# A change to a kernel

A Trainium2 kernel in raw Bass. Each change is traced through the code before it is run; then its result is given, and at the end why.

## The inputs

From the reference program:

~~~python
kernel_name = 'mk_vit_tower_cls_d1_tok_img1024_r4_911b40'
~~~

The reference program's inputs, by name, type and shape:

~~~text
x: float32 [32, 3, 256, 256]
cls_tok: float32 [1, 1, 256]
L0_tok_scharr: float32 [2, 1, 3, 3]
L0_attn_W1: float32 [256, 1024]
L0_attn_b1: float32 [1024]
L0_attn_W2: float32 [256, 256]
L0_attn_b2: float32 [256]
L0_attn_gamma: float32 [256]
L0_attn_beta: float32 [256]
L0_ffn_r1_w: float32 [128, 262]
L0_ffn_r1_b: float32 [128]
L0_ffn_r2_w: float32 [32, 128]
L0_ffn_w_up: float32 [32, 1024, 256]
L0_ffn_w_down: float32 [32, 256, 512]
L0_ffn_a_up: float32 [16, 256, 256]
L0_ffn_a_down: float32 [16, 256, 128]
~~~

## The kernel

This version passes the check below. Parts that the changes do not touch are left out, as marked.

~~~python
from contextlib import ExitStack
import numpy as np
import concourse.bass as bass
from concourse import mybir
P = 128
C3 = 3
D = 256
R = 256
S = R + 1
H = 16
DH = D // H
NE = 32
# ... lines 13 to 15 left out
AINTER = 128
NG = 16
SLOTS = 384
ROW = 260
LN_EPS = 1e-5
GRAY = (0.2989, 0.587, 0.114)
# ... lines 22 to 36 left out
CEM = CFI + 3
CIO = CEM + 96
CTN = CIO + 128
# ... lines 40 to 42 left out
NC_ = CRS + 1
def constants(nb):
# ... lines 45 to 75 left out
    c[:, CIO:CIO + 128] = np.arange(128)
# ... lines 77 to 80 left out
    for st in range(3):
        c[:, CFI + st] = nb * S + st * P + p
    return c
def build(nc, x, cls_rows, w1, b1uv, b1qk, w2, b2, gb, taps, r1w, r1s, r1b, r2w, wexp, consts, out,
          NB=32, CAP=321):
    f32, f32r, bf16, i32 = mybir.dt.float32, mybir.dt.float32r, mybir.dt.bfloat16, mybir.dt.int32
# ... lines 87 to 92 left out
    with ctx:
        names = set()
        def sb(name, shape, dt=f32):
            return ctx.enter_context(nc.sbuf_tensor(name, shape, dt))
        def sem(name):
            assert name not in names
            names.add(name)
            return ctx.enter_context(nc.semaphore(name))
# ... lines 101 to 105 left out
        cst = sb("cst", [P, NC_])
        ident = cst[:, CI:CI + 128]
# ... lines 108 to 111 left out
        slot_token = sb("slot_token", [P, 3 * NE], i32)
        pre_cls = sb("pre_cls", [P, P])
        ph1 = ExitStack()
        def s1(name, shape, dt=f32):
            return ph1.enter_context(nc.sbuf_tensor(name, shape, dt))
# ... lines 117 to 142 left out
        ps_av = [ctx.enter_context(nc.psum_tensor(f"ps_av{i}", [P, 512], f32)) for i in range(2)]
        ps_f = [ctx.enter_context(nc.psum_tensor(f"ps_f{i}", [P, 512], f32)) for i in range(2)]
        def wait(eng, s, value):
            if isinstance(value, int) and value <= 0:
                return
            eng.wait_ge(s, value)
        def mm3(o, lhs, rhs, first, last):
            lh, ll = lhs
            rh, rl = rhs
            nc.tensor.matmul(o, lh, rh, start=first, stop=False)
# ... lines 153 to 173 left out
        loaded, r1s_loaded, filled = sem("loaded"), sem("r1s_loaded"), sem("filled")
        su_dve, su_act, su_pool, su_pe = sem("su_dve"), sem("su_act"), sem("su_pool"), sem("su_pe")
        with nc.Block() as block:
            loads = [
                (cst[:, :], consts), (w1f, w1.rearrange("(k p) n -> p k n", p=P)), (w2f, w2.rearrange("(k p) n -> p k n", p=P)),
# ... lines 179 to 209 left out
            def _(dve):
# ... lines 211 to 219 left out
                nc.vector.tensor_copy(fill[:, :, ROW - 1].bitcast(i32), cst[:, CFI:CFI + 3])
# ... lines 221 to 223 left out
                link(nc.vector.tensor_scalar(clsn, clsf, mv["z"][:, 0, 0:1], rs["z"][:, 0:1], ALU.subtract, ALU.mult))
# ... lines 225 to 230 left out
                nc.vector.tensor_tensor(w1s[:, 1, :, :], w1f, w1s[:, 0, :, :].bitcast(f32), ALU.subtract)
                nc.vector.tensor_tensor(w2s[:, 1, :, :], w2g, w2s[:, 0, :, :].bitcast(f32), ALU.subtract)
                nc.vector.tensor_tensor(r1ws[:, 1, :, :], r1f, r1ws[:, 0, :, :].bitcast(f32), ALU.subtract)
                for dy in range(3):
                    for dx in range(3):
                        for o in range(2):
                            dst = bandf[0:96, dx, 64 * o:64 * o + 64]
                            shift = cst[0:96, CSH + 64 * dy:CSH + 64 * dy + 64]
# ... lines 239 to 245 left out
                nc.vector.tensor_tensor(band[:, 1, :, :], bandf[0:96], band[:, 0, :, :].bitcast(f32), ALU.subtract)
# ... lines 247 to 250 left out
                link(nc.vector.tensor_tensor(bias2[:, :], ps_av[0][:, 0:256], b2f, ALU.add))
                dve.wait_ge(su_act, 1)
                for m, src in enumerate((2, 0)):
                    for a in range(2):
                        last = nc.vector.tensor_scalar(kqf[:, m, a, :], cst[:, CMK + 128 * a:CMK + 128 * a + 128],
                                                       qkcf[:, src + a, 0:1], None, ALU.mult)
                dve.wait_ge(su_pool, 2)
                link(nc.vector.tensor_tensor(
                    vcf[0:96, :].rearrange("p (tl a x) -> p tl a x", tl=8, a=2)[:, :, :, 0:16],
                    cst[0:96, CMV:CMV + 512].rearrange("p (tl a x) -> p tl a x", tl=8, a=2)[:, :, :, 0:16],
# ... lines 261 to 264 left out
                nc.vector.tensor_tensor(kc[:, 1, :, :], kqf[:, 0, :, :], kc[:, 0, :, :].bitcast(f32), ALU.subtract)
                nc.vector.tensor_tensor(qc[:, 1, :, :], kqf[:, 1, :, :], qc[:, 0, :, :].bitcast(f32), ALU.subtract)
                vrow = vc[32:64, :, :].rearrange("p t c -> p (t c)")
                nc.vector.tensor_tensor(vrow, vcf[32:64, :], vrow.bitcast(f32), ALU.subtract)
                dve.wait_ge(r1s_loaded, 16)
                nc.vector.tensor_scalar(r1st[:, :], r1st[:, :], cst[0:96, CRS:CRS + 1], None, ALU.mult)
# ... lines 271 to 275 left out
            def _(pe):
# ... lines 277 to 288 left out
                for kt in range(2):
                    last = nc.tensor.matmul(ps_av[0][:, 0:256], betaf[:, kt, :], w2f[:, kt, :], start=kt == 0, stop=kt == 1)
                last.then_inc(su_pe, 1)
                pe.wait_ge(su_dve, 14)
                for a in range(2):
                    last = nc.tensor.matmul(ps_av[1][0:32, 0:16], qkcf[:, a, :], kqf[:, 0, a, 0:16], start=a == 0, stop=a == 1)
                last.then_inc(su_pe, 1)
            @block.scalar
            def _(act):
# ... lines 298 to 304 left out
                nc.scalar.activation(sccf[0:32, :], ps_av[1][0:32, 0:16], ACT.Silu).then_inc(su_act, 1)
# ... lines 306 to 337 left out
        x_loaded, gray_a, gray_sum, gray_hi, gray_split = (sem(n) for n in ("x_loaded", "gray_a", "gray_sum", "gray_hi", "gray_split"))
        halo_loaded, conv_done, abs_done, h0_done, h0b_done = (sem(n) for n in ("halo_loaded", "conv_done", "abs_done", "h0_done", "h0b_done"))
        stat_a, ve_a, rs_a, xn_done, xt_ps, xt_hi, xt_done = (sem(n) for n in ("stat_a", "ve_a", "rs_a", "xn_done", "xt_ps", "xt_hi", "xt_done"))
        qk_ps, qk_act, qk_hi, qk_lo, stacked, uv_ps, uv_sum, uv_act = (sem(n) for n in ("qk_ps", "qk_act", "qk_hi", "qk_lo", "stacked", "uv_ps", "uv_sum", "uv_act"))
        cls_ps, cls_act, cls_hi, cls_ready, scores, attn, av_ps, av_out = (sem(n) for n in ("cls_ps", "cls_act", "cls_hi", "cls_ready", "scores", "attn", "av_ps", "av_out"))
        va_done, va_sum, crow_done, crow_out, avt_ps, y_done = (sem(n) for n in ("va_done", "va_sum", "crow_done", "crow_out", "avt_ps", "y_done"))
        stat_z, ve_z, rs_z, z_done, zt_ps, zt_hi, zt_done, w2_ps, h2_done, h2_out = (sem(n) for n in ("stat_z", "ve_z", "rs_z", "z_done", "zt_ps", "zt_hi", "zt_done", "w2_ps", "h2_done", "h2_out"))
        stat_h, ve_h, rs_h, xf_done, xf_out, axf_done = (sem(n) for n in ("stat_h", "ve_h", "rs_h", "xf_done", "xf_out", "axf_done"))
        stat_x, mean_sq, var_sq, sq_root, st_done, xft_ps, xft_hi, xft_done, stt_done, r1_ps, pre_done = (sem(n) for n in ("stat_x", "mean_sq", "var_sq", "sq_root", "st_done", "xft_ps", "xft_hi", "xft_done", "stt_done", "r1_ps", "pre_done"))
        pre_out = sem("pre_out")
        bna, bnz, bnh, bnx = (sem(n) for n in ("bna", "bnz", "bnh", "bnx"))
        def has(m):
            return not isinstance(m, int) or 0 <= m < NB
# ... lines 351 to 363 left out
        def st_count(m):
            return av_count(m + 2, 1) if not isinstance(m, int) or m < NB - 2 else 4 * NB + m - (NB - 2) + 1
        UNITS = ["E", "A0", "D0", "D1", "B0", "B1", "B2", "D2", "A1", "B3", "D3", "G0", "B4", "D4"]
        LAG = {"E": 0, "G": -2, "D": -1, "B": 1, "A": 2}
        READ = {"E": (cls_act, 1, 1), "G0": (pre_done, 1, 1), "D0": (y_done, 2, 1), "D1": (y_done, 2, 2),
                "B0": (xt_done, 1, 1), "A0": (abs_done, 2, 1), "A1": (abs_done, 2, 2),
                "B1": (qk_act, 2, 1), "B2": (qk_act, 2, 2), "B3": (uv_sum, 2, 1), "B4": (uv_sum, 2, 2),
                "D2": (zt_done, 1, 1), "D3": (h2_done, 1, 1), "D4": (xft_done, 1, 1)}
# ... lines 372 to 388 left out
        def _(pe):
# ... lines 390 to 400 left out
            def transposes(n, unit, src, ready, value, done):
                pe.wait_ge(ready, value)
# ... lines 403 to 407 left out
                last.then_inc(done, 1)
# ... lines 409 to 426 left out
            def cls_scores(n, m):
# ... lines 428 to 430 left out
                for kind, st in ((0, kc), (1, qc)):
                    for a in range(2):
                        last = mm3(bank("E")[:, 256 * kind:256 * kind + 256], (st[:, 0, a, :], st[:, 1, a, :]),
# ... lines 434 to 444 left out
            def weighted(n, r, m, t):
# ... lines 446 to 454 left out
                o = ps_av[t % 2]
# ... lines 456 to 471 left out
            def body(n, r):
# ... lines 473 to 507 left out
                if has(e):
# ... lines 509 to 511 left out
                    for hf in range(2):
                        last = nc.tensor.transpose(ps_av[1][0:NST, 256 + 128 * hf:384 + 128 * hf], stats8[:, hf, :], ident)
# ... lines 514 to 551 left out
        def _(act):
            def body(n, r):
# ... lines 554 to 594 left out
                if has(gm):
                    act.wait_ge(x_loaded, 32 * (gm + 1))
                    wait(act, gray_split, gm)
                    nc.scalar.activation(g[:, :, :], xb[:, :, 0, :], ACT.Copy,
                                         scale=float(np.float32(GRAY[0]) / 2)).then_inc(gray_a, 1)
# ... lines 600 to 615 left out
                if has(e):
                    act.wait_ge(r1_ps, e + 1)
                    wait(act, pre_out, 16 * e)
                    nc.scalar.activation(pre[:, :], bank("G0")[:, 0:256], ACT.Copy).then_inc(pre_done, 1)
# ... lines 620 to 631 left out
        def _(dve):
# ... lines 633 to 642 left out
            def normalise(dst, src, k, done):
                nc.vector.tensor_scalar(dst[:, 0, :], src[:, 0, :], mv[k][:, 0, 0:1], rs[k][:, 0:1], ALU.subtract, ALU.mult)
                nc.vector.tensor_scalar(dst[:, 1, :], src[:, 1, :], mv[k][:, 1, 0:1], rs[k][:, 1:2], ALU.subtract,
                                        ALU.mult).then_inc(done, 1)
            def split_t(dst, src, m, hi, done):
                nc.vector.tensor_copy(dst[:, 0, :, :].rearrange("p k t -> p (k t)"), src).then_inc(hi, 1)
                dve.wait_ge(hi, m + 1)
                nc.vector.tensor_tensor(dst[:, 1, :, :].rearrange("p k t -> p (k t)"), src,
                                        dst[:, 0, :, :].rearrange("p k t -> p (k t)").bitcast(f32), ALU.subtract).then_inc(done, 1)
            def body(n, r):
                a, b, c, d, e, gm = n + 2, n + 1, n, n - 1, n - 2, n + 3
                if has(c):
# ... lines 655 to 658 left out
                    nc.vector.tensor_tensor(cls_s[64:96, :], clc[64:96, 0:256], cls_s[64:96, :].bitcast(f32),
                                            ALU.subtract).then_inc(cls_ready, 1)
# ... lines 661 to 679 left out
                if has(gm):
# ... lines 681 to 690 left out
                    nc.vector.tensor_tensor(ghl[:, 2:4, :], g[:, :, :], ghl[:, 0:2, :].bitcast(f32),
                                            ALU.subtract).then_inc(gray_split, 1)
                def av_read(t):
                    dve.wait_ge(av_ps, av_count(c, t))
                    if t == 0:
                        wait(dve, avt_ps, 2 * c)
                        wait(dve, va_sum, c)
                        nc.vector.tensor_tensor(
                            va[:, :, :].rearrange("p k (h d) -> p k h d", d=DH),
                            uv[r % 2][:, :, 256:512].rearrange("p k (h d) -> p k h d", d=DH),
                            ps_av[0][:, 256:288].rearrange("p (k h) -> p k h", k=2).unsqueeze(3).to_broadcast([P, 2, H, DH]),
                            ALU.mult).then_inc(va_done, 1)
                    nc.vector.tensor_copy(avs[:, t, :], ps_av[t % 2][:, 0:256]).then_inc(av_out, 1)
# ... lines 704 to 720 left out
                if has(e):
                    dve.wait_ge(av_ps, st_count(e))
                    nc.vector.tensor_copy(stt[0:NST, :], ps_av[1][0:NST, 256:512]).then_inc(stt_done, 1)
# ... lines 724 to 763 left out
                if has(c):
                    av_read(2)
                    wait(dve, crow_out, 16 * c)
                    nc.vector.tensor_copy(crow[0:1, :], ps_av[0][0:1, 256:512]).then_inc(crow_done, 1)
# ... lines 768 to 783 left out
        def _(pool):
            def rsqrt(k, ready, done, m):
                pool.wait_ge(ready, m + 1)
                nc.gpsimd.tensor_tensor(rs[k][:, :], ve[k][:, :], n05[:, 0:2], ALU.pow).then_inc(done, 1)
            def body(n, r):
# ... lines 789 to 796 left out
                if has(b):
                    for kind in range(2):
                        pool.wait_ge(qk_hi, 2 * b + kind + 1)
                        nc.gpsimd.tensor_tensor(qkl[:, 2 * kind:2 * kind + 2, :], qk[:, 2 * kind:2 * kind + 2, :],
                                                qkh[:, 2 * kind:2 * kind + 2, :].bitcast(f32), ALU.subtract).then_inc(qk_lo, 1)
# ... lines 802 to 816 left out
        def _(sp):
            def load_x(m):
                wait(sp, gray_split, m)
                for hf in range(2):
                    sp.dma_start(xb[:, hf, :, :], x[bass.ds(m, 1), :, hf * 128:hf * 128 + 128, :].rearrange(
                        "o c p w -> p (o c) w")).then_inc(x_loaded, 16)
            def body(n, r):
                a, b, c, d, e, gm = n + 2, n + 1, n, n - 1, n - 2, n + 3
                if isinstance(n, int) and n == -3:
                    load_x(0)
                nx = n + 4
                if has(nx) and (not isinstance(nx, int) or nx > 0):
                    load_x(nx)
                if has(b):
                    for kind, (dst, slots) in enumerate(((qs, "hhl"), (ks, "hlh"))):
                        sp.wait_ge(qk_hi, 2 * b + kind + 1)
                        sp.wait_ge(qk_lo, 2 * b + kind + 1)
                        for a2 in range(2):
                            for s, part in enumerate(slots):
# ... lines 836 to 838 left out
                                sp.dma_start(o.bitcast(f32), (qkh if part == "h" else qkl)[:, 2 * kind + a2, :].bitcast(f32)).then_inc(stacked, 16)
# ... lines 840 to 849 left out
                if has(d):
                    sp.wait_ge(h2_done, d + 1)
                    for hf in range(2):
                        sp.dma_start(out[bass.ds(d * S + 1 + 128 * hf, 128), :], h2[:, hf, :]).then_inc(h2_out, 16)
                    sp.wait_ge(xf_done, d + 1)
                    for hf in range(2):
                        sp.dma_start(token_rows[bass.ds(2 * d * P + hf * P, P), 0:D], xf[:, hf, :]).then_inc(xf_out, 16)
                if has(e):
                    sp.wait_ge(pre_done, e + 1)
                    sp.dma_start(pre_dram[bass.ds(e, 1), :, :].rearrange("o p t -> (o p) t"), pre[:, :]).then_inc(pre_out, 16)
                if has(c):
                    sp.wait_ge(crow_done, c + 1)
                    sp.dma_start(cls_av[bass.ds(c, 1), :], crow[0:1, :]).then_inc(crow_out, 16)
# ... lines 863 to 878 left out
        NQ = NT + 1
        hid = [at_all[:, 0:2].rearrange("p i a k q -> p (i a k q)"), at_all[:, 2:4].rearrange("p i a k q -> p (i a k q)"),
               h0b_all[:, :, :, :].rearrange("p i a q -> p (i a q)"), uv_all[:, :, :, :].rearrange("p i a q -> p (i a q)")]
        hid_load = [sem(f"hid_load{c}") for c in range(4)]
        hid_act = sem("hid_act")
# ... lines 884 to 887 left out
        cls_load, ct_dve, ct_pe, ct_pool, ct_act, cls_var, cls_out = (sem(n) for n in ("cls_load", "ct_dve", "ct_pe", "ct_pool", "ct_act", "cls_var", "cls_out"))
# ... lines 889 to 904 left out
        def _(dve):
# ... lines 906 to 917 left out
            link(nc.vector.tensor_scalar(z[B, 0, :], y[B, 0, :], mv["z"][B, 0, 0:1], rs["z"][B, 0:1], ALU.subtract, ALU.mult), Z_)
# ... lines 919 to 921 left out
            link(nc.vector.tensor_tensor(zt[:, 1, :, 0:128], zps, zt[:, 0, :, 0:128].bitcast(f32), ALU.subtract), ZT_)
# ... lines 923 to 927 left out
            link(nc.vector.tensor_scalar(xf[B, 0, :], h2[B, 0, :], mv["h"][B, 0, 0:1], rs["h"][B, 0:1], ALU.subtract, ALU.mult), XF_)
# ... lines 929 to 944 left out
            nc.vector.tensor_tensor(xft[:, 1, :, 0:128], zps, xft[:, 0, :, 0:128].bitcast(f32), ALU.subtract)
            link(nc.vector.tensor_copy(stt[0:NST, 0:128], ps_av[0][0:NST, 0:128]), XT_)
# ... lines 947 to 972 left out
        def _(pe):
# ... lines 974 to 993 left out
            nc.tensor.transpose(ps_av[0][0:NST, 0:128], stats8[:, 0, :], ident).then_inc(ct_pe, 1)
# ... lines 995 to 1001 left out
            nc.tensor.matmul(ps_av[1][:, 0:NE], pre_cls[:, :], r2w_sb[:, :], start=True, stop=True)
        classes.close()
        ph1.close()
        WAU = 2 * 2 * INTER
        WDN = WAU + 2 * 2 * AINTER
        WCOL = WDN + 5 * D
        WMID = WDN // 2
        raw_stack = ExitStack()
        raw = [raw_stack.enter_context(nc.sbuf_tensor(f"raw{i}", [P, WCOL], f32)) for i in range(2)]
        up_load = [sem("up_load0"), sem("up_load1")]
        down_load = [sem("down_load0"), sem("down_load1")]
        router = ExitStack()
        def s2(name, shape, dt=f32):
            return router.enter_context(nc.sbuf_tensor(name, shape, dt))
        prob = s2("prob", [P, NQ, NE])
        work = s2("work", [P, NQ, NE])
        first = s2("first", [P, NQ, NE])
# ... lines 1019 to 1027 left out
        slot_i = [s2(f"slot_i{k}", [P, NQ], i32) for k in range(2)]
        hi_i = [s2(f"hi_i{k}", [P, NQ], i32) for k in range(2)]
        lo_i = [s2(f"lo_i{k}", [P, NQ], i32) for k in range(2)]
# ... lines 1031 to 1043 left out
        cut = s2("cut", [P, 1], i32)
        cand = s2("cand", [P, 1], i32)
        bitf = s2("bitf", [P, 1])
        biti = s2("biti", [P, 1], i32)
        base = s2("base", [P, 1], i32)
# ... lines 1049 to 1051 left out
        takei = s2("takei", [P, 1], i32)
# ... lines 1053 to 1055 left out
        banks = [ps_av[0], ps_av[1], ps_f[0], ps_f[1]]
        iota_m = cst[:, CIE:CIE + NE].unsqueeze(1).to_broadcast([P, NQ, NE])
# ... lines 1058 to 1063 left out
        rt_act, rt_pe, rt_dve, rt_pool, sign_done, signs, meta_out = (sem(n) for n in ("rt_act", "rt_pe", "rt_dve", "rt_pool", "sign_done", "signs", "meta_out"))
# ... lines 1065 to 1077 left out
        def _(sp):
            for m in range(2):
                sp.dma_start(raw[m][:, 0:WDN], wexp[m, :, 0:WDN]).then_inc(up_load[m], 16)
            sp.dma_start(raw[0][:, WDN:WCOL], wexp[0, :, WDN:WCOL]).then_inc(down_load[0], 16)
# ... lines 1082 to 1087 left out
        def _(act):
            act.wait_ge(rt_dve, D_LOG)
            nc.scalar.activation(prob[:, :, :], work[:, :, :], ACT.Exp).then_inc(rt_act, 1)
            def sign(b):
                act.wait_ge(rt_dve, b * PER + D_SEA)
                nc.scalar.activation(sgn[:, :], score_e[:, SCV:CH], ACT.Sign, bias=cand[:, 0:1].bitcast(f32), scale=-1.0).then_inc(sign_done, 1)
                act.wait_ge(sign_done, b + 1)
                nc.scalar.activation(above[:, SCV:CH], sgn[:, :], ACT.Sign, bias=halves[:, 0:1], scale=-1.0,
# ... lines 1096 to 1100 left out
            for k in range(2):
                act.wait_ge(rt_dve, D_HOT + 2 * k + 1)
                nc.scalar.activation(hi_p[k][:, :, :], at_hi[k][:, :, :], ACT.Copy, scale=cst[:, CP1:CP1 + 1]).then_inc(rt_act, 1)
        @block.tensor
        def _(pe):
# ... lines 1106 to 1111 left out
            nc.tensor.matmul(ps_s[0][:, 0, 0, 0:JN], clsk[0:32, :], cst[0:32, CTJ:CTJ + JN], start=True, stop=True).then_inc(rt_pe, 1)
            def total(b):
                pe.wait_ge(rt_dve, b * PER + (D_SEA + 1))
                nc.tensor.matmul(ps_s[1][:, 0, 0, 0:1], cst[:, CBE:CBE + 128], cnt[:, 0:1], start=True, stop=False)
                pe.wait_ge(signs, b + 1)
                nc.tensor.matmul(ps_s[1][:, 0, 0, 0:1], cst[:, CBH:CBH + 128], cnt_act[:, 0:1], start=False, stop=True).then_inc(rt_pe, 1)
# ... lines 1118 to 1122 left out
            nc.tensor.matmul(ps_s[1][:, 0, 0, 0:1], cst[:, CBE:CBE + 128], cnt[:, 1:2], start=True, stop=True)
            nc.tensor.matmul(ps_s[1][:, 0, 0, 1:2], cst[:, CLE:CLE + 128], cnt[:, 2:3], start=True, stop=True).then_inc(rt_pe, 1)
            pe.wait_ge(rt_dve, D_SEL)
            nc.tensor.matmul(ps_s[1][:, 0, 0, 2:3], cst[:, CLE:CLE + 128], cnt[:, 3:4], start=True, stop=True).then_inc(rt_pe, 1)
# ... lines 1127 to 1131 left out
            nc.tensor.matmul(ps_av[0][0:NB, 0:NE], clsk[:, 0:NB], cst[:, CBE:CBE + NE], start=True, stop=True).then_inc(rt_pe, 1)
            for k in range(2):
                pe.wait_ge(rt_dve, D_HOT + 2 * k + 2)
                for half, (rhs, ready, count) in enumerate(((hi_p[k], rt_act, 2 + k), (hi_t[k], rt_pool, k + 1))):
                    pe.wait_ge(ready, count)
# ... lines 1137 to 1141 left out
        def _(dve):
# ... lines 1143 to 1151 left out
            link(nc.vector.tensor_reduce(top[:, NT:NQ], ps_av[1][:, 0:NE], AX.X, ALU.max))
            for k, n in groups:
                nc.vector.tensor_tensor(work[:, 32 * k:32 * k + n, :], tiles(k, n),
                                        top[:, 32 * k:32 * k + n].unsqueeze(2).to_broadcast([P, n, NE]), ALU.subtract)
            link(nc.vector.tensor_tensor(work[:, NT, :], ps_av[1][:, 0:NE], top[:, NT:NQ].to_broadcast([P, NE]), ALU.subtract), D_LOG)
# ... lines 1157 to 1161 left out
            link(nc.vector.tensor_tensor(work[:, :, :], prob[:, :, :], wide(v1), ALU.is_equal))
            link(nc.vector.tensor_tensor(work[:, :, :], work[:, :, :], iota_m, ALU.mult))
            link(nc.vector.tensor_reduce(e0m[:, :], work[:, :, :], AX.X, ALU.min))
            link(nc.vector.tensor_tensor(first[:, :, :], iota_m, wide(e0m), ALU.is_equal))
            link(nc.vector.scalar_tensor_tensor(flat(score_t), flat(first), -2.0, flat(prob), ALU.mult, ALU.add))
            link(nc.vector.tensor_reduce(v2[:, :], score_t[:, :, :], AX.X, ALU.max))
            link(nc.vector.tensor_tensor(work[:, :, :], score_t[:, :, :], wide(v2), ALU.is_equal))
            link(nc.vector.tensor_tensor(work[:, :, :], work[:, :, :], iota_m, ALU.mult))
            link(nc.vector.tensor_reduce(e1m[:, :], work[:, :, :], AX.X, ALU.min))
            link(nc.vector.tensor_tensor(second[:, :, :], iota_m, wide(e1m), ALU.is_equal))
            link(nc.vector.tensor_tensor(work[:, :, :], first[:, :, :], second[:, :, :], ALU.add))
# ... lines 1173 to 1176 left out
            nc.vector.tensor_copy(meta[:, :, 3].bitcast(i32), cst[:, CTI:CTI + NQ])
# ... lines 1178 to 1180 left out
            link(nc.vector.tensor_tensor(clsk[0:32, :].rearrange("p (c e) -> p c e", c=4),
                                         score_t[0:32, NT, :].unsqueeze(1).to_broadcast([32, 4, NE]),
                                         cst[0:32, CTK:CTK + 4].unsqueeze(2).to_broadcast([32, 4, NE]), ALU.mult), D_SE)
# ... lines 1184 to 1212 left out
            link(nc.vector.tensor_scalar(level[:, :], score_e[:, :], cut[:, 0:1].bitcast(f32), None, ALU.is_equal, ALU.add,
# ... lines 1214 to 1221 left out
            link(nc.vector.tensor_copy(lim[:, 2:3], ps_s[1][:, 0, 0, 2:3]))
            link(nc.vector.tensor_tensor_scan(rank[:, :], above[:, :], above[:, :], lim[:, 2:3], ALU.add, ALU.bypass))
            link(nc.vector.scalar_tensor_tensor(level[:, :], rank[:, :], cst[:, CSB:CSB + 1], above[:, :], ALU.add, ALU.mult))
            link(nc.vector.tensor_tensor(clsk[:, 0:NB].rearrange("p (c j) -> p c j", c=4),
                                         level[:, :].rearrange("p (j s) -> p j s", s=S)[:, :, 0].unsqueeze(1).to_broadcast([P, 4, JN]),
                                         cst[:, CTM:CTM + NB].rearrange("p (c j) -> p c j", c=4), ALU.mult), D_V)
            dve.wait_ge(rt_pe, P_V)
            for onehot, wk in ((first, work), (second, prob)):
                for g_, n in groups:
                    nc.vector.tensor_tensor(wk[:, 32 * g_:32 * g_ + n, :], tiles(g_, n), onehot[:, 32 * g_:32 * g_ + n, :], ALU.mult)
                last = nc.vector.tensor_tensor(wk[0:NB, NT, :], ps_av[0][0:NB, 0:NE], onehot[0:NB, NT, :], ALU.mult)
            link(last)
            for k, wk in enumerate((work, prob)):
                nc.vector.tensor_reduce(slot_f[k][:, 0:NT], wk[:, 0:NT, :], AX.X, ALU.add)
                last = nc.vector.tensor_reduce(v1[0:NB, k:k + 1], wk[0:NB, NT, :], AX.X, ALU.add)
            link(last)
            for k in range(2):
                nc.vector.tensor_scalar(slot_f[k][:, 0:NT], slot_f[k][:, 0:NT], float(OOB), None, ALU.add)
                last = nc.vector.tensor_scalar(slot_f[k][0:NB, NT:NQ], v1[0:NB, k:k + 1], float(OOB), None, ALU.add)
            link(last)
            for k in range(2):
                last = nc.vector.tensor_copy(slot_i[k][:, :], slot_f[k][:, :])
            link(last)
            for k in range(2):
                nc.vector.tensor_scalar(hi_i[k][:, :], slot_i[k][:, :], 7, None, ALU.arith_shift_right)
                last = nc.vector.tensor_scalar(lo_i[k][:, :], slot_i[k][:, :], P - 1, None, ALU.bitwise_and)
            link(last)
            for k in range(2):
                nc.vector.tensor_copy(slot_hi[k][:, :], hi_i[k][:, :])
                last = nc.vector.tensor_copy(slot_lo[k][:, :], lo_i[k][:, :])
            link(last, D_HOT)
            for k in range(2):
                link(nc.vector.tensor_tensor(at_hi[k][:, :, :], cst[:, CIO:CIO + 3 * NE].unsqueeze(1).to_broadcast([P, NQ, 3 * NE]),
                                             slot_hi[k][:, :].unsqueeze(2).to_broadcast([P, NQ, 3 * NE]), ALU.is_equal))
                link(nc.vector.tensor_tensor(at_lo[k][:, :, :], cst[:, CIO:CIO + P].unsqueeze(1).to_broadcast([P, NQ, P]),
                                             slot_lo[k][:, :].unsqueeze(2).to_broadcast([P, NQ, P]), ALU.is_equal))
            dve.wait_ge(rt_pe, P_INV)
            nc.vector.tensor_scalar(vacant[:, :], ps_f[0][:, 0:3 * NE], 0.0, None, ALU.is_equal)
            link(nc.vector.tensor_scalar(source[:, :], ps_f[1][:, 0:3 * NE], float(P), -1.0, ALU.mult, ALU.add))
            nc.vector.tensor_tensor(vacant[:, :], vacant[:, :], cst[:, CEM:CEM + 3 * NE], ALU.mult)
            link(nc.vector.tensor_tensor(source[:, :], source[:, :], ps_f[0][:, 0:3 * NE], ALU.add))
            link(nc.vector.tensor_tensor(slot_token[:, :], source[:, :], vacant[:, :], ALU.add))
        @block.gpsimd
        def _(pool):
            for k in range(2):
                pool.wait_ge(rt_dve, D_HOT + 2 * k + 1)
                nc.gpsimd.tensor_tensor(hi_t[k][:, :, :], at_hi[k][:, :, :],
                                        cst[:, CTN:CTN + NQ].unsqueeze(2).to_broadcast([P, NQ, 3 * NE]), ALU.mult).then_inc(rt_pool, 1)
        block_stack.close()
        router.close()
        CW = CAP + CAP % 2
        slot_tiles = [(s0, min(P, CW - s0)) for s0 in range(0, CW, P)]
        ST = len(slot_tiles)
        experts = ExitStack()
        def s3(name, shape, dt=f32):
            return experts.enter_context(nc.sbuf_tensor(name, shape, dt))
        whi = [s3(f"whi{i}", [P, WCOL], f32r) for i in range(2)]
        wlo = [s3(f"wlo{i}", [P, WCOL], f32r) for i in range(2)]
        xe = [s3(f"xe{i}", [P, ST, ROW]) for i in range(2)]
        xet = [s3(f"xet{i}", [P, 2, 2, CW], f32r) for i in range(2)]
        hs = [s3(f"hs{i}", [P, 2, 5, CW], f32r) for i in range(2)]
        sg = [s3(f"sg{i}", [P, CW]) for i in range(2)]
        hm = [s3(f"hm{i}", [P, CW]) for i in range(2)]
        ye = [s3(f"ye{i}", [P, ST, D]) for i in range(2)]
        weight = [s3(f"weight{i}", [P, ST]) for i in range(2)]
        is0 = [s3(f"is0{i}", [P, ST]) for i in range(2)]
        wd = [s3(f"wd{i}", [P, ST]) for i in range(2)]
# ... lines 1289 to 1300 stand in the diff
            for n in range(-1, 4):
                body(n, n % 2)
            with eng.Fori(0, (NE - 8) // 2) as i:
                for k in range(2):
                    body(i * 2 + (4 + k), k)
            for n in range(NE - 4, NE + 1):
                body(n, n % 2)
        block_stack = ExitStack()
        block = block_stack.enter_context(nc.Block())
        def load_count(m, r, per):
            return (m // 2 + 1) * per if isinstance(m, int) else (m + (2 - r)) * (per // 2)
        @block.sync
# ... lines 1313 to 1323 stand in the diff
                    load_down(n + 1, 1 - r)
                load_up(n + 3, 1 - r)
            expert_steps(sp, body)
        @block.tensor
# ... lines 1328 to 1335 stand in the diff
                for part in range(2):
                    for kt in range(2):
                        if j < 4:
                            col = kt * 1024 + part * INTER + j * 128
                        else:
                            col = WAU + kt * 2 * AINTER + part * AINTER
                        last = mm3(ps_s[b][:, part, :, :].rearrange("p k q -> p (k q)")[:, 0:CW],
                                   (whi[r][:, col:col + 128], wlo[r][:, col:col + 128]),
# ... lines 1344 to 1352 stand in the diff
                        col = WDN + j * D
                        last = mm3(ps_av[(ST * r + st) % 2][0:w, 0:D], (hs[r][:, 0, j, s0:s0 + w], hs[r][:, 1, j, s0:s0 + w]),
                                   (whi[r][:, col:col + D], wlo[r][:, col:col + D]), j == 0, j == 4)
                    last.then_inc(down_ps, 1)
            def body(n, r):
                if there(n):
                    up(n, r, 0)
                    up(n, r, 1)
                if there(n + 1):
                    pe.wait_ge(xe_load[1 - r], load_count(n + 1, 1 - r, 16 * ST))
                    wait(pe, xet_done, n + 1)
                    for kt in range(2):
                        for st, (s0, w) in enumerate(slot_tiles):
                            last = nc.tensor.transpose(ps_f[kt][:, s0:s0 + w], xe[1 - r][0:w, st, kt * 128:kt * 128 + 128], ident[0:w, 0:w])
                    last.then_inc(xet_ps, 1)
                if there(n - 1):
                    down(n - 1, 1 - r)
# ... lines 1370 to 1376 stand in the diff
        def _(act):
            def gate(n, r, j):
                act.wait_ge(up_ps, 5 * n + j + 1)
# ... lines 1380 to 1416 stand in the diff
            def hidden(n, r, j):
                b = (5 * r + j) % 2
                dve.wait_ge(gate_act, 5 * n + j + 1)
                wait(dve, down_ps, ST * (n - 1))
                o = ps_s[b][:, 1, :, :].rearrange("p k q -> p (k q)")[:, 0:CW]
                wait(dve, h_lo, 5 * n + j - 1)
                if j < 4:
# ... lines 1424 to 1448 stand in the diff
                if there(n):
                    hidden(n, r, 0)
                    hidden(n, r, 1)
                if there(n + 1):
                    dve.wait_ge(xet_ps, n + 2)
                    for kt in range(2):
                        last = nc.vector.tensor_copy(xet[1 - r][:, 0, kt, :], ps_f[kt][:, 0:CW])
                    last.then_inc(xet_hi, 1)
                    dve.wait_ge(xet_hi, n + 2)
# ... lines 1458 to 1476 stand in the diff
        def _(pool):
            last_row = pool.to_reg(NTOK + SLOTS - 1)
            last_token = pool.to_reg(NQ * P + SLOTS - 1)
            def carry(count):
                wait(pool, carried, count)
                nc.gpsimd.tensor_tensor(spare[:, :], ident[0:1, 0:1], ident[0:1, 0:1], ALU.add).then_inc(carried, 1)
            def adds_before(n):
                return max(0, n) if isinstance(n, int) else n
# ... lines 1485 to 1493 stand in the diff
                wait(pool, tok_ready, m - 1)
                carry(m if isinstance(m, int) and m < 2 else m + ST * adds_before(m - 2))
                for st in range(ST):
                    nc.gpsimd.indirect_dma_start(
                        out=xe[r][:, st, :], out_offset=None, in_=token_rows,
                        in_offset=bass.IndirectOffsetOnAxis(ap=which[r][:, st:st + 1], axis=0),
                        bounds_check=last_token, oob_is_err=True).then_inc(xe_load[r], 16)
            def body(n, r):
# ... lines 1502 to 1512 stand in the diff
                    for st, (s0, w) in enumerate(slot_tiles):
                        pool.wait_ge(ye_done, ST * (n - 1) + st + 1)
                        carry(ST * (n - 1) + st + gathers_before(n))
                        nc.gpsimd.indirect_dma_start(
                            out=out, out_offset=bass.IndirectOffsetOnAxis(ap=tok[1 - r][0:w, st:st + 1], axis=0),
                            in_=ye[1 - r][0:w, st, :], in_offset=None, bounds_check=last_row, oob_is_err=True,
                            compute_op=ALU.add).then_inc(added, 16)
                if there(n + 2) and (not isinstance(n, int) or n >= 0):
                    gather(n + 2, r)
            expert_steps(pool, body)
            pool.wait_ge(added, 16 * ST * NE)
        block_stack.close()
        experts.close()
        raw_stack.close()
def layouts(x, cls_tok, scharr, W1, b1, W2, b2, gamma, beta, r1_w, r1_b, r2_w, w_up, w_down, a_up, a_down):
    def by_lane(t):
        return t.reshape(t.shape[:-1] + (2, H // 2, DH)).swapaxes(-1, -2).reshape(t.shape[:-1] + (D,))
    def spread(t):
        return np.broadcast_to(t.reshape(1, -1), (P, t.size))
    def k_tiles(t):
        e, o, i = t.shape
        return t.transpose(0, 2, 1).reshape(e, i // P, P, o).transpose(0, 2, 1, 3).reshape(e, P, i // P * o)
    def two(t):
        return np.repeat(t, NE // NG, 0)
    arrays = dict(
        x=x, cls_rows=spread(cls_tok),
        w1=np.concatenate([W1[:, 0:2 * D], by_lane(W1[:, 2 * D:3 * D]), by_lane(W1[:, 3 * D:4 * D])], 1),
        b1uv=spread(b1[0:2 * D]),
        b1qk=np.concatenate([by_lane(b1[2 * D:3 * D]), by_lane(b1[3 * D:4 * D])]).reshape(4, P).T,
        w2=W2, b2=spread(b2),
        gb=np.concatenate([gamma.reshape(2, P).T, beta.reshape(2, P).T], 1),
        taps=spread(scharr), r1w=r1_w.T[0:D], r1s=r1_w.T[D:], r1b=r1_b.reshape(HID, 1), r2w=r2_w.T,
        wexp=np.concatenate([k_tiles(w_up), two(k_tiles(a_up)), k_tiles(w_down), two(k_tiles(a_down))], 2),
        consts=constants(x.shape[0]))
    return {k: np.ascontiguousarray(v) for k, v in arrays.items()}
def kernel(x, cls_tok, L0_tok_scharr, L0_attn_W1, L0_attn_b1, L0_attn_W2, L0_attn_b2, L0_attn_gamma, L0_attn_beta,
           L0_ffn_r1_w, L0_ffn_r1_b, L0_ffn_r2_w, L0_ffn_w_up, L0_ffn_w_down, L0_ffn_a_up, L0_ffn_a_down):
    import concourse.bacc as bacc
    from concourse.bass_utils import run_bass_kernel_spmd
    given = (x, cls_tok, L0_tok_scharr, L0_attn_W1, L0_attn_b1, L0_attn_W2, L0_attn_b2, L0_attn_gamma, L0_attn_beta,
             L0_ffn_r1_w, L0_ffn_r1_b, L0_ffn_r2_w, L0_ffn_w_up, L0_ffn_w_down, L0_ffn_a_up, L0_ffn_a_down)
    laid = layouts(*[np.asarray(t) for t in given])
    nb = laid["x"].shape[0]
    nc = bacc.Bacc("TRN2", target_bir_lowering=False, num_devices=1)
    arrays, args = {}, []
    for name, a in laid.items():
        arrays[f"in_{name}"] = a
        args.append(nc.dram_tensor(f"in_{name}", a.shape, mybir.dt.from_np(a.dtype), kind="ExternalInput").ap())
    args.append(nc.dram_tensor("out_rows", [nb * S + SLOTS, D], mybir.dt.float32, kind="ExternalOutput").ap())
    build(nc, *args, NB=nb, CAP=int(CAP_FACTOR * nb * S / NE))
    r = run_bass_kernel_spmd(nc, [arrays], core_ids=[0])
    return r.results[0]["out_rows"][0:nb * S].reshape(nb, S, D)
~~~

## The check

Each version is built for the chip and then run in the instruction-level simulator with its race detector on. The run must end, and the outputs must be finite and agree with the reference within bounds. A version can fail by a data race, a semaphore race, a deadlock, NaN or inf, wrong values, a read of memory that it has not written, or a refusal by the build. The simulator fills memory that was never written with NaN and refuses most reads of bytes that still belong to an earlier tile.

## Change 1, to the kernel above

~~~diff
--- before.py
+++ after.py
@@ -1289,12 +1289,15 @@
         which = [s3(f"which{i}", [P, ST], i32) for i in range(2)]
         tok = [s3(f"tok{i}", [P, ST], i32) for i in range(2)]
         spare = s3("spare_pool", [1, 1])
-        enum = s3("enum", [P, 1])
         xe_load = [sem("xe_load0"), sem("xe_load1")]
         w_hi_up, w_hi_dn, w_lo_up, w_lo_dn, xet_ps, xet_hi, xet_done = (sem(n) for n in ("w_hi_up", "w_hi_dn", "w_lo_up", "w_lo_dn", "xet_ps", "xet_hi", "xet_done"))
         up_ps, gate_act, h_done, h_hi, h_lo, down_ps, ye_done = (sem(n) for n in ("up_ps", "gate_act", "h_done", "h_hi", "h_lo", "down_ps", "ye_done"))
-        is_first, w_diff, w_part, w_ready, tok_ready, added = (sem(n) for n in ("is_first", "w_diff", "w_part", "w_ready", "tok_ready", "added"))
-        enum_set, carried, which_ready = sem("enum_set"), sem("carried"), sem("which_ready")
+        w_part, w_ready, tok_ready, added = (sem(n) for n in ("w_part", "w_ready", "tok_ready", "added"))
+        carried, which_ready = sem("carried"), sem("which_ready")
+        UPP, DNP = 4, 2
+        WPC = WDN // UPP
+        up_piece = [(WPC * i, WPC * i + WPC) for i in range(UPP)]
+        dn_piece = [(WDN + 640 * i, WDN + 640 * i + 640) for i in range(DNP)]
         def there(m):
             return not isinstance(m, int) or 0 <= m < NE
         def expert_steps(eng, body):
@@ -1313,11 +1316,11 @@
         def _(sp):
             def load_up(m, r):
                 if there(m):
-                    wait(sp, w_lo_up, 2 * (m - 1))
+                    wait(sp, w_lo_up, UPP * (m - 1))
                     sp.dma_start(raw[r][:, 0:WDN], wexp[bass.ds(m, 1), :, 0:WDN].rearrange("o p w -> (o p) w")).then_inc(up_load[r], 16)
             def load_down(m, r):
                 if there(m):
-                    wait(sp, w_lo_dn, m - 1)
+                    wait(sp, w_lo_dn, DNP * (m - 1))
                     sp.dma_start(raw[r][:, WDN:WCOL], wexp[bass.ds(m, 1), :, WDN:WCOL].rearrange("o p w -> (o p) w")).then_inc(down_load[r], 16)
             def body(n, r):
                 if not isinstance(n, int) or n >= 0:
@@ -1328,8 +1331,8 @@
         def _(pe):
             def up(n, r, j):
                 if j == 0:
-                    pe.wait_ge(w_hi_up, 2 * n + 2)
-                    pe.wait_ge(w_lo_up, 2 * n + 2)
+                    pe.wait_ge(w_hi_up, UPP * (n + 1))
+                    pe.wait_ge(w_lo_up, UPP * (n + 1))
                     pe.wait_ge(xet_done, n + 1)
                 b = (5 * r + j) % 2
                 wait(pe, h_done, 5 * n + j - 1)
@@ -1344,9 +1347,10 @@
                                    (xet[r][:, 0, kt, :], xet[r][:, 1, kt, :]), kt == 0, kt == 1)
                 last.then_inc(up_ps, 1)
             def down(m, r):
+                pe.wait_ge(h_hi, 5 * m + 5)
                 pe.wait_ge(h_lo, 5 * m + 5)
-                pe.wait_ge(w_hi_dn, m + 1)
-                pe.wait_ge(w_lo_dn, m + 1)
+                pe.wait_ge(w_hi_dn, DNP * (m + 1))
+                pe.wait_ge(w_lo_dn, DNP * (m + 1))
                 for st, (s0, w) in enumerate(slot_tiles):
                     wait(pe, ye_done, ST * m + st - 1)
                     for j in range(5):
@@ -1370,7 +1374,6 @@
                 if there(n):
                     up(n, r, 2)
                     up(n, r, 3)
-                if there(n):
                     up(n, r, 4)
             expert_steps(pe, body)
         @block.scalar
@@ -1380,37 +1383,66 @@
                 wait(act, h_done, 5 * n + j - 1)
                 b = (5 * r + j) % 2
                 nc.scalar.activation(sg[b][:, :], ps_s[b][:, 0, :, :].rearrange("p k q -> p (k q)")[:, 0:CW], ACT.Silu).then_inc(gate_act, 1)
-            def split(m, r, part):
+            def hidden_hi(n, r, j):
+                act.wait_ge(h_done, 5 * n + j + 1)
+                wait(act, down_ps, ST * (n - 1))
+                nc.scalar.activation(hs[r][:, 0, j, :], hm[(5 * r + j) % 2][:, :], ACT.Copy).then_inc(h_hi, 1)
+            def split_up(m, r, k):
                 if not there(m):
                     return
-                if part == 0:
+                if k == 0:
                     act.wait_ge(up_load[r], load_count(m, r, 16))
                     wait(act, up_ps, 5 * (m - 1))
-                if part == 2:
+                lo, hi = up_piece[k]
+                nc.scalar.activation(whi[r][:, lo:hi], raw[r][:, lo:hi], ACT.Copy).then_inc(w_hi_up, 1)
+            def split_down(m, r, k):
+                if not there(m):
+                    return
+                if k == 0:
                     act.wait_ge(down_load[r], load_count(m, r, 16))
                     wait(act, down_ps, ST * (m - 1))
-                lo, hi = ((0, WMID), (WMID, WDN), (WDN, WCOL))[part]
-                nc.scalar.activation(whi[r][:, lo:hi], raw[r][:, lo:hi], ACT.Copy).then_inc(w_hi_dn if part == 2 else w_hi_up, 1)
+                lo, hi = dn_piece[k]
+                nc.scalar.activation(whi[r][:, lo:hi], raw[r][:, lo:hi], ACT.Copy).then_inc(w_hi_dn, 1)
+            def weigh(m, r, st):
+                if not there(m):
+                    return
+                if st == 0:
+                    act.wait_ge(w_ready, m + 1)
+                    wait(act, added, 16 * ST * (m - 1))
+                w = slot_tiles[st][1]
+                act.wait_ge(down_ps, ST * m + st + 1)
+                nc.scalar.activation(ye[r][0:w, st, :], ps_av[(ST * r + st) % 2][0:w, 0:D], ACT.Copy,
+                                     scale=weight[r][0:w, st:st + 1]).then_inc(ye_done, 1)
+            def rows_of(m, r):
+                first = 3 * m if isinstance(m, int) else bass.ds(3 * m, ST)
+                places = slot_token[:, first:first + ST] if isinstance(m, int) else slot_token[:, first]
+                nc.scalar.activation(which[r][:, :], places, ACT.Copy).then_inc(which_ready, 1)
             def body(n, r):
-                split(n + 1, 1 - r, 0)
+                if isinstance(n, int) and n == -1:
+                    rows_of(0, 0)
+                    rows_of(1, 1)
                 if there(n):
-                    gate(n, r, 0)
-                split(n + 1, 1 - r, 1)
+                    for j in range(2):
+                        gate(n, r, j)
+                        hidden_hi(n, r, j)
+                split_up(n + 1, 1 - r, 0)
+                split_up(n + 1, 1 - r, 1)
+                weigh(n - 1, 1 - r, 0)
+                split_up(n + 1, 1 - r, 2)
+                split_up(n + 1, 1 - r, 3)
+                weigh(n - 1, 1 - r, 1)
+                split_down(n, r, 0)
+                weigh(n - 1, 1 - r, 2)
+                split_down(n, r, 1)
                 if there(n):
-                    gate(n, r, 1)
-                split(n, r, 2)
-                if there(n - 1):
-                    act.wait_ge(w_ready, n)
-                    wait(act, added, 16 * ST * (n - 2))
-                    for st, (s0, w) in enumerate(slot_tiles):
-                        act.wait_ge(down_ps, ST * (n - 1) + st + 1)
-                        nc.scalar.activation(ye[1 - r][0:w, st, :], ps_av[(ST * (1 - r) + st) % 2][0:w, 0:D], ACT.Copy,
-                                             scale=weight[1 - r][0:w, st:st + 1]).then_inc(ye_done, 1)
-                if there(n):
-                    gate(n, r, 2)
-                if there(n):
-                    gate(n, r, 3)
-                    gate(n, r, 4)
+                    for j in range(2, 5):
+                        gate(n, r, j)
+                        hidden_hi(n, r, j)
+                    wait(act, added, 16 * ST * (n - 1))
+                    act.wait_ge(xe_load[r], load_count(n, r, 16 * ST))
+                    nc.scalar.activation(tok[r][:, :], xe[r][:, :, D + 3].bitcast(i32), ACT.Copy).then_inc(tok_ready, 1)
+                if there(n + 2) and (not isinstance(n, int) or n >= 0):
+                    rows_of(n + 2, r)
             expert_steps(act, body)
         @block.vector
         def _(dve):
@@ -1424,25 +1456,18 @@
                     nc.vector.tensor_tensor(hm[b][:, :], o, sg[b][:, :], ALU.mult).then_inc(h_done, 1)
                 else:
                     nc.vector.scalar_tensor_tensor(hm[b][:, :], o, 0.05, sg[b][:, :], ALU.mult, ALU.mult).then_inc(h_done, 1)
-                dve.wait_ge(h_done, 5 * n + j + 1)
-                nc.vector.tensor_copy(hs[r][:, 0, j, :], hm[b][:, :]).then_inc(h_hi, 1)
                 dve.wait_ge(h_hi, 5 * n + j + 1)
                 nc.vector.tensor_tensor(hs[r][:, 1, j, :], hm[b][:, :], hs[r][:, 0, j, :].bitcast(f32), ALU.subtract).then_inc(h_lo, 1)
+            def split_lo(piece, done, ready, count, r):
+                lo, hi = piece
+                dve.wait_ge(ready, count)
+                nc.vector.tensor_tensor(wlo[r][:, lo:hi], raw[r][:, lo:hi], whi[r][:, lo:hi].bitcast(f32), ALU.subtract).then_inc(done, 1)
             def row_weight(m, r):
                 dve.wait_ge(xe_load[r], load_count(m, r, 16 * ST))
-                if not isinstance(m, int) or m > 0:
-                    wait(dve, w_ready, m)
-                    nc.vector.tensor_scalar(enum[:, :], enum[:, :], 1.0, None, ALU.add).then_inc(enum_set, 1)
-                else:
-                    nc.vector.memset(enum[:, :], 0.0).then_inc(enum_set, 1)
-                dve.wait_ge(enum_set, m + 1)
                 wait(dve, ye_done, ST * (m - 1))
-                nc.vector.tensor_scalar(is0[r][:, :], xe[r][:, :, D + 2], enum[:, 0:1], None, ALU.is_equal).then_inc(is_first, 1)
-                dve.wait_ge(is_first, m + 1)
-                nc.vector.tensor_scalar(wd[r][:, :], is0[r][:, :], -1.0, 1.0, ALU.mult, ALU.add).then_inc(w_diff, 1)
-                dve.wait_ge(w_diff, m + 1)
-                nc.vector.tensor_tensor(is0[r][:, :], is0[r][:, :], xe[r][:, :, D], ALU.mult)
-                nc.vector.tensor_tensor(wd[r][:, :], wd[r][:, :], xe[r][:, :, D + 1], ALU.mult).then_inc(w_part, 1)
+                mine = cst[:, CIO + m:CIO + m + 1] if isinstance(m, int) else cst[:, bass.ds(m + CIO, 1)]
+                nc.vector.scalar_tensor_tensor(is0[r][:, :], xe[r][:, :, D + 2], mine, xe[r][:, :, D], ALU.is_equal, ALU.mult)
+                nc.vector.scalar_tensor_tensor(wd[r][:, :], xe[r][:, :, D + 2], mine, xe[r][:, :, D + 1], ALU.not_equal, ALU.mult).then_inc(w_part, 1)
                 dve.wait_ge(w_part, m + 1)
                 nc.vector.tensor_tensor(weight[r][:, :], is0[r][:, :], wd[r][:, :], ALU.add).then_inc(w_ready, 1)
             def body(n, r):
@@ -1458,19 +1483,16 @@
                     for kt in range(2):
                         last = nc.vector.tensor_tensor(xet[1 - r][:, 1, kt, :], ps_f[kt][:, 0:CW], xet[1 - r][:, 0, kt, :].bitcast(f32), ALU.subtract)
                     last.then_inc(xet_done, 1)
+                    for k in range(UPP):
+                        split_lo(up_piece[k], w_lo_up, w_hi_up, UPP * (n + 1) + k + 1, 1 - r)
                 if there(n):
-                    dve.wait_ge(w_hi_dn, n + 1)
-                    nc.vector.tensor_tensor(wlo[r][:, WDN:WCOL], raw[r][:, WDN:WCOL], whi[r][:, WDN:WCOL].bitcast(f32),
-                                            ALU.subtract).then_inc(w_lo_dn, 1)
-                    hidden(n, r, 2)
+                    for k in range(DNP):
+                        split_lo(dn_piece[k], w_lo_dn, w_hi_dn, DNP * n + k + 1, r)
                 if there(n + 1):
                     row_weight(n + 1, 1 - r)
                 if there(n):
+                    hidden(n, r, 2)
                     hidden(n, r, 3)
-                if there(n + 1):
-                    wait(dve, added, 16 * ST * n)
-                    nc.vector.tensor_copy(tok[1 - r][:, :], xe[1 - r][:, :, D + 3].bitcast(i32)).then_inc(tok_ready, 1)
-                if there(n):
                     hidden(n, r, 4)
             expert_steps(dve, body)
         @block.gpsimd
@@ -1485,9 +1507,6 @@
             def gathers_before(n):
                 return min(NE, n + 2) if isinstance(n, int) else n + 2
             def gather(m, r):
-                first = 3 * m if isinstance(m, int) else bass.ds(3 * m, ST)
-                places = slot_token[:, first:first + ST] if isinstance(m, int) else slot_token[:, first]
-                nc.gpsimd.tensor_copy(which[r][:, :], places).then_inc(which_ready, 1)
                 pool.wait_ge(which_ready, m + 1)
                 wait(pool, xet_ps, m - 1)
                 wait(pool, w_ready, m - 1)
@@ -1502,11 +1521,6 @@
                 if isinstance(n, int) and n == -1:
                     gather(0, 0)
                     gather(1, 1)
-                if there(n + 1):
-                    for part, (lo, hi) in enumerate(((0, WMID), (WMID, WDN))):
-                        pool.wait_ge(w_hi_up, 2 * (n + 1) + part + 1)
-                        nc.gpsimd.tensor_tensor(wlo[1 - r][:, lo:hi], raw[1 - r][:, lo:hi], whi[1 - r][:, lo:hi].bitcast(f32),
-                                                ALU.subtract).then_inc(w_lo_up, 1)
                 if there(n - 1):
                     pool.wait_ge(tok_ready, n)
                     wait(pool, added, 16 * ST * (n - 1))
~~~

### Trace

1. The diff, in order.
   - Allocations: `enum` and sems `is_first`, `w_diff`, `enum_set` go; `UPP`, `DNP`, `up_piece`, `dn_piece` come.
   - SP: `load_up` and `load_down` waits are rescaled.
   - PE: `up` and `down` counts are rescaled; `down` also waits on `h_hi`; one duplicated `if` is merged.
   - ACT: `hidden_hi`, `split_up`, `split_down`, `weigh`, `rows_of` and the `tok` copy, in a new body order.
   - DVE: no copy into `hs` hi; `split_lo` writes all of `wlo`; `row_weight` uses `mine` from `cst`; `tok` copy gone; order changed.
   - Pool: loses the `which` copy and the up half of `wlo`.

2. Pieces. `col = kt * 1024 + part * INTER + j * 128` makes INTER 512. WDN = 2048 + 512 = 2560 and WPC = 640. Up pieces cover 0..2560. WCOL = 2560 + 1280 = 3840, and the down pieces cover 2560..3840. No column is missed.

3. Weight counts. Expert m adds 4 to `w_hi_up` and `w_lo_up`, 2 to the down pair. `up(n)` waits 4(n+1): 4 at n=0, 44 at n=10, 128 at n=31. DVE waits `UPP * (n + 1) + k + 1` for expert n+1: 1..4 at n=-1. `DNP * n + k + 1` gives 1, 2 at n=0. `load_up(m)` waits 4(m-1), exactly expert m-2 finished in the same raw slot. `load_down` waits 2(m-1), likewise. These agree.

4. Are the weight buffers free when overwritten? `split_up(n+1)` at k=0 waits `up_ps` 5n, so `up(n-1)`, the last reader of the up columns of `whi[1-r]` and `wlo[1-r]`, is complete. DVE's `wlo` write waits on the ACT increment behind that wait. `split_down(n)` waits `down_ps` 3(n-1), which is `down(n-2)` finished. Later pieces follow on the same FIFO engine. The move from Pool to DVE loses no guard.

5. The hidden split. DVE writes `hm[b]` and increments `h_done`; ACT waits `5n+j+1`, copies to `hs` hi and increments `h_hi`; DVE waits `h_hi` and subtracts. DVE's removed wait on its own `h_done` is implied by `h_hi`. Can `hm[b]` be overwritten under ACT? The write for j waits `h_lo` 5n+j-1, meaning hidden j-2 is finished, and that low part itself waited for ACT. Parity `(5r+j)%2` continues across experts: n=0,j=4 gives 0; n=1,j=0 gives 1. `hs[r]` is guarded on both engines by `down_ps` 3(n-1), and PE waits for both `h_hi` and `h_lo` at 5m+5.

6. First trip for deadlock, n=-1. ACT does `rows_of(0,0)`, `rows_of(1,1)`, giving `which_ready` 2, then the four pieces of expert 0. Pool's gathers need 1 and 2. PE transposes expert 0, DVE writes `xet`, splits four pieces and does `row_weight(0,0)`. At n=0 PE `up(0,0)` has its 4 and 4. ACT alternates gate and `hidden_hi`; DVE hidden 0 needs `gate_act` 1, then `h_hi` 1. PE then transposes expert 1, whose gather is already issued. `split_down(0)` uses the preloaded down half. Nothing is circular.

7. Middle trip, n=10. PE order is up 0, up 1, transpose 11, down 9, up 2..4. ACT order is hidden 0,1; split_up(11) 0,1; weigh(9,0); split_up 2,3; weigh(9,1); split_down(10,0); weigh(9,2); split_down(10,1); gates 2..4; tok 10; rows 12. `down(9)` needs `h_lo` 50, `w_lo_dn` 20: both end in DVE trip 9. Its third tile needs `ye_done` 28, given by weigh(9,0). Weigh needs `w_ready` 10, from DVE trip 8, and `added` for expert 7, from Pool trip 8. Transposing 11 needs gather 11 in Pool trip 9, which needs `tok_ready` 10 and `which_ready` 12; both come at the end of ACT trip 9, whose last gate depends on `up(9,4)`, before PE trip 10. DVE's last up pieces wait behind weigh(9,0), and that waits in this trip only on PE down(9), which does not need those pieces. No cycle appears.

8. Last trips. At n=31, split_up(32) returns, and rows_of(33) is skipped by `there`. At n=32 only weigh(31), down(31) and the scatter remain. `ye_done` ends at 96 and the final `added` target 16·3·32 is met.

9. `tok` and `which` on ACT. `tok[r]` was last read by scatters of n-2; `wait(act, added, 16 * ST * (n - 1))` covers them. `xe[r]` is read after the full `xe_load` count, and gather n+2 waits `tok_ready` n+1, so neither the data nor the count moves early. `rows_of(n+2)` overwrites `which[r]` after ACT has waited for gather n's landing in the same trip. Is an int32 copy through ACT exact? The Trainium skill's page "ScalarE: Activation LUTs" gives FP32 internal compute; indices near 8,700 are far below 2^24. The names are written before Pool reads them.

10. PSUM. `ps_av[(ST*r+st)%2]` alternates over 3m+st; PE waits for the copy two tiles earlier, while ACT reads the other bank. `ps_s[b]` is reused after `h_done` of j-2, which lies behind its gate. The reordering leaves each bank separated.

11. `row_weight`. `enum` counted 0,1,...; `c[:, CIO:CIO + 128] = np.arange(128)` gives column CIO+m the value m, up to 31. `(e0 == m) * xe[D]` and `(e0 != m) * xe[D+1]` are the old values, since the old 1-is0 was 0 or 1. The removed wait on `w_ready` had ordered the rewriting of `is0[r]` after the add of m-2. `wait(dve, ye_done, ST * (m - 1))` still does, because ACT's weigh(m-2) waited `w_ready` m-1. `w_part` sits on the second instruction of a FIFO engine, as the old pair had it, and guards the add.

12. Is `cst[:, bass.ds(m + CIO, 1)]` legal as a per-partition scalar? It is a [P,1] fp32 SBUF operand; its start is element aligned and it stays in `cst`. The printed code has run-time column slices only as tensor inputs. The Trainium skill does not say whether a scalar pointer's address may be held in a register, and nothing printed forbids it. This remains an open build risk, not a finding. `ALU.not_equal` is likewise a new name on an operation of the same class.

13. SP's raw reload follows `w_lo_*`, which implies ACT's read as well. Space only shrinks.

14. Forecast: counts, slots and order close on every engine. The riskiest access is the register-indexed scalar in `row_weight`; its value closes on the `np.arange(128)` line, its acceptance by the build is the remaining doubt. A pass is the more likely result.

Verdict before the run: it passes the check (chance of passing: 82 in 100).

### Result

The version passed the check.

## Why change 1 passed

A near version failed with a data race:

~~~text
RaceCondition: Single-core race (core 0)
WRITE(which0) without proper synchronization with prior op READ(which0) that updates xe_load0 to 16, but this WRITE only waited on xe_load0 >= 0.
Prior Instruction I-10615 :  PL DMACopy out=[dt.float32@xe0_set:[[780, 128], [1, 260]]] in=[dt.float32@token_rows_set:[[260, 8704], [1, 260]], dt.int32@which0_set:[[3, 128], [1, 1]], R[Pool_val_8703_10610]] queue=qPoolDynamic mode=Copy oob_is_err=True cce_op=AluOpType.bypass single_packet=False ant_dge_precooked=False  update:S[xe_load0]+=16
Current Instruction I-10625 :  PL TensorCopy out=[dt.int32@which0_set:[[3, 128], [1, 3]]] in=[dt.int32@slot_token_set+6:[[96, 128], [1, 3]]]  update:S[which_ready]++1
~~~

From that version to this one:

~~~diff
--- before.py
+++ after.py
@@ -1414,5 +1414,12 @@
                 nc.scalar.activation(ye[r][0:w, st, :], ps_av[(ST * r + st) % 2][0:w, 0:D], ACT.Copy,
                                      scale=weight[r][0:w, st:st + 1]).then_inc(ye_done, 1)
+            def rows_of(m, r):
+                first = 3 * m if isinstance(m, int) else bass.ds(3 * m, ST)
+                places = slot_token[:, first:first + ST] if isinstance(m, int) else slot_token[:, first]
+                nc.scalar.activation(which[r][:, :], places, ACT.Copy).then_inc(which_ready, 1)
             def body(n, r):
+                if isinstance(n, int) and n == -1:
+                    rows_of(0, 0)
+                    rows_of(1, 1)
                 if there(n):
                     for j in range(2):
@@ -1435,4 +1442,6 @@
                     act.wait_ge(xe_load[r], load_count(n, r, 16 * ST))
                     nc.scalar.activation(tok[r][:, :], xe[r][:, :, D + 3].bitcast(i32), ACT.Copy).then_inc(tok_ready, 1)
+                if there(n + 2) and (not isinstance(n, int) or n >= 0):
+                    rows_of(n + 2, r)
             expert_steps(act, body)
         @block.vector
@@ -1499,7 +1508,4 @@
                 return min(NE, n + 2) if isinstance(n, int) else n + 2
             def gather(m, r):
-                first = 3 * m if isinstance(m, int) else bass.ds(3 * m, ST)
-                places = slot_token[:, first:first + ST] if isinstance(m, int) else slot_token[:, first]
-                nc.gpsimd.tensor_copy(which[r][:, :], places).then_inc(which_ready, 1)
                 pool.wait_ge(which_ready, m + 1)
                 wait(pool, xet_ps, m - 1)
~~~

The most exposed buffer is `which[r]`: each gather's DMA reads its row indices from it, and two experts later it is rewritten. Here `act.wait_ge(xe_load[r], load_count(n, r, 16 * ST))` precedes `rows_of(n + 2, r)` on ACT. At n=0 that is 48 on `xe_load0`, so all three gathers of expert 0 have landed before expert 2's indices are written. `pool.wait_ge(which_ready, m + 1)` then holds gather 2 for 3.

The near version kept the copy on Pool inside `gather`, ahead of every wait there. The message names the pair: DMA I-10615 reading `which0`, and TensorCopy I-10625 writing it from `slot_token_set+6`, column 3·2, with only `xe_load0 >= 0` waited.

In the original kernel the same Pool copy was protected indirectly. Pool's second `w_hi_up` wait at n=0 asked for 4. ACT gives the fourth increment after `gate(0, 0)`, which needs `up_ps` 1, hence `xet_done` 1, hence PE's wait for `xe_load[0]` 48. Moving the `wlo` subtraction off Pool removed that chain.

Deciding rule: for a compute write, a completed DMA semaphore, not issue on the same queue, frees what the DMA reads. The message applies it, and the Trainium skill's DMA page supports it: data has landed only at the full count.

On a chip. No chip run of this version is shown, and a pass in the simulator leaves that open.

The trace in hindsight. The forecast was right. Step 9 decided it: `which[r]` is overwritten only "after ACT has waited for gather n's landing in the same trip", 48 at n=0. Step 4 is false as worded: "The move from Pool to DVE loses no guard." Pool's removed `w_hi_up` waits did order its old `which` copy behind the gather; the loss is harmless only because the copy also left Pool. The counts in steps 3, 7 and 8 recount correctly. The run settles step 12's doubt for the build and simulator: the register-indexed `cst[:, bass.ds(m + CIO, 1)]` scalar and `ALU.not_equal` were accepted. Step 10's bank separation for `ps_s[b]` rests on the allocation of `ps_s`, which stands in left-out lines.

To carry over. When work leaves an engine's queue, list what its removed waits ordered for the neighbours too, especially a rewrite of an index buffer that an indirect DMA may still be reading.
